# Overlapping the three two-block transform loops on the Vector engine, and reordering the start of the per-super maxima stage

A Trainium2 kernel in raw Bass, reviewed for correctness before it was run.

## The reference

~~~python
import numpy as np
import jax
import jax.numpy as jnp
def _softmax(x, axis=-1):
    return jax.nn.softmax(x, axis=axis)
def _gelu(x):
    return jax.nn.gelu(x, approximate=True)
def _silu(x):
    return jax.nn.silu(x)
def _sigmoid(x):
    return jax.nn.sigmoid(x)
def _layernorm(x, axis=-1, eps=1e-05):
    m = jnp.mean(x, axis=axis, keepdims=True)
    v = jnp.var(x, axis=axis, keepdims=True)
    return (x - m) / jnp.sqrt(v + eps)
def _scatter_add(tgt, idx, src, axis=0):
    return tgt.at[idx].add(src)
def _segment_sum(src, seg, n):
    return jax.ops.segment_sum(src, seg, n)
kernel_name = 'mk_gnn_resnorm_d2_gnn_r8_e57a64'
def setup_inputs(seed: int=0):
    np.random.seed(seed)
    _w = jnp.asarray
    def _rec_inputs():
        import jax
        import jax.numpy as jnp
        _gk = jax.random.key(seed)
        x = -0.0005121 + 1.001 * jax.random.normal(jax.random.fold_in(_gk, 1), (12500, 64), jnp.float32)
        src = jax.random.randint(jax.random.fold_in(_gk, 2), (400000,), 0, 12500, jnp.int32)
        dst = jax.random.randint(jax.random.fold_in(_gk, 3), (400000,), 0, 12500, jnp.int32)
        _o = jnp.argsort(dst, stable=True)
        src = src[_o]
        dst = dst[_o]
        return (x, src, dst)
    x, src, dst = _rec_inputs()
    def _L0_gnn_setup():
        import jax, jax.numpy as jnp
        import numpy as np
        N_NODES = 6250
        NEG_SLOPE = 0.01
        key = jax.random.key(seed)
        ks = jax.random.split(key, 5)
        N, E, D = (N_NODES, 100000, 64)
        x = jax.random.normal(ks[0], (N, D), dtype=jnp.float32)
        edge_index = jax.random.randint(ks[1], (2, E), 0, N, dtype=jnp.int64)
        W1 = jax.random.normal(ks[2], (2 * D, D), dtype=jnp.float32) * (1.0 / np.sqrt(2 * D))
        b1 = jnp.zeros((D,), dtype=jnp.float32)
        W2 = jax.random.normal(ks[3], (D, D), dtype=jnp.float32) * (1.0 / np.sqrt(D))
        b2 = jnp.zeros((D,), dtype=jnp.float32)
        return {'x': x, 'edge_index': edge_index, 'W1': W1, 'b1': b1, 'W2': W2, 'b2': b2}
    _L0_gnn_all = _L0_gnn_setup()
    _L0_gnn_in = {k: v for k, v in _L0_gnn_all.items() if k in ('W1', 'b1', 'W2', 'b2')}
    del _L0_gnn_all
    def _L1_gnn_setup():
        import jax, jax.numpy as jnp
        import numpy as np
        DIM = 64
        HEADS = 4
        N_NODES = 6250
        N_EDGES = 100000
        NEG_SLOPE = 0.2
        key = jax.random.key(seed)
        k1, k2, k3, k4, k5 = jax.random.split(key, 5)
        meta_x = jax.random.normal(k1, (N_NODES, DIM), dtype=jnp.float32)
        meta_edge_index = jax.random.randint(k2, (2, N_EDGES), 0, N_NODES, dtype=jnp.int64)
        glorot = float(np.sqrt(2.0 / (DIM + HEADS * DIM)))
        W = jax.random.normal(k3, (DIM, HEADS * DIM), dtype=jnp.float32) * glorot
        att_src = jax.random.normal(k4, (1, HEADS, DIM), dtype=jnp.float32) * glorot
        att_dst = jax.random.normal(k5, (1, HEADS, DIM), dtype=jnp.float32) * glorot
        bias = jnp.zeros((DIM,), dtype=jnp.float32)
        return {'meta_x': meta_x, 'meta_edge_index': meta_edge_index, 'W': W, 'att_src': att_src, 'att_dst': att_dst, 'bias': bias}
    _L1_gnn_all = _L1_gnn_setup()
    _L1_gnn_in = {k: v for k, v in _L1_gnn_all.items() if k in ('W', 'att_src', 'att_dst', 'bias')}
    del _L1_gnn_all
    return {'x': x, 'src': src, 'dst': dst, 'L0_gnn_W1': _L0_gnn_in['W1'], 'L0_gnn_b1': _L0_gnn_in['b1'], 'L0_gnn_W2': _L0_gnn_in['W2'], 'L0_gnn_b2': _L0_gnn_in['b2'], 'L1_gnn_W': _L1_gnn_in['W'], 'L1_gnn_att_src': _L1_gnn_in['att_src'], 'L1_gnn_att_dst': _L1_gnn_in['att_dst'], 'L1_gnn_bias': _L1_gnn_in['bias']}
def reference(x, src, dst, L0_gnn_W1, L0_gnn_b1, L0_gnn_W2, L0_gnn_b2, L1_gnn_W, L1_gnn_att_src, L1_gnn_att_dst, L1_gnn_bias):
    import jax
    import jax.numpy as jnp
    def _L0_gnn_ref(x, edge_index, W1, b1, W2, b2):
        import jax, jax.numpy as jnp
        import numpy as np
        N_NODES = 6250
        NEG_SLOPE = 0.01
        src = edge_index[0]
        dst = edge_index[1]
        x_i = x[dst]
        x_j = x[src]
        msg_in = jnp.concatenate([x_i, x_j - x_i], axis=-1)
        h = jax.nn.leaky_relu(msg_in @ W1 + b1, NEG_SLOPE)
        h = jax.nn.leaky_relu(h @ W2 + b2, NEG_SLOPE)
        out = jax.ops.segment_sum(h, dst, num_segments=x.shape[0])
        return out
    def _L1_gnn_ref(meta_x, meta_edge_index, W, att_src, att_dst, bias):
        import jax, jax.numpy as jnp
        import numpy as np
        DIM = 64
        HEADS = 4
        N_NODES = 6250
        N_EDGES = 100000
        NEG_SLOPE = 0.2
        N = meta_x.shape[0]
        loops = jnp.arange(N, dtype=meta_edge_index.dtype)
        edge = jnp.concatenate([meta_edge_index, jnp.stack([loops, loops])], axis=1)
        src, dst = (edge[0], edge[1])
        x = (meta_x @ W).reshape(N, HEADS, DIM)
        a_src = jnp.sum(x * att_src, axis=-1)
        a_dst = jnp.sum(x * att_dst, axis=-1)
        logits = a_src[src] + a_dst[dst]
        logits = jax.nn.leaky_relu(logits, NEG_SLOPE)
        seg_max = jax.ops.segment_max(logits, dst, num_segments=N)
        ex = jnp.exp(logits - seg_max[dst])
        seg_sum = jax.ops.segment_sum(ex, dst, num_segments=N)
        alpha = ex / (seg_sum[dst] + 1e-16)
        msg = x[src] * alpha[:, :, None]
        out = jax.ops.segment_sum(msg, dst, num_segments=N)
        return out.mean(axis=1) + bias
    edge_index = jnp.stack([src, dst])
    x = _layernorm(x + _L0_gnn_ref(x, edge_index, L0_gnn_W1, L0_gnn_b1, L0_gnn_W2, L0_gnn_b2), axis=-1)
    x = _layernorm(x + _L1_gnn_ref(x, edge_index, L1_gnn_W, L1_gnn_att_src, L1_gnn_att_dst, L1_gnn_bias), axis=-1)
    return x
_drawn_inputs = setup_inputs
def setup_inputs(seed=0):
    import zlib
    import numpy as np
    out = dict(_drawn_inputs(seed))
    spreads = {'L0_gnn_b1': (0.0, 0.1), 'L0_gnn_b2': (0.0, 0.1), 'L1_gnn_bias': (0.0, 0.1)}
    factors = {'L1_gnn_att_src': 4.224, 'L1_gnn_att_dst': 8.0}
    for name, (base, spread) in spreads.items():
        noise = np.random.default_rng([zlib.crc32(name.encode()), seed]).standard_normal(out[name].shape)
        drawn = base * np.exp(spread * noise) if base else spread * noise
        out[name] = jnp.asarray(drawn.astype(out[name].dtype))
    for name, factor in factors.items():
        out[name] = (out[name] * factor).astype(out[name].dtype)
    return out
~~~

## The kernel before

This version passed the check below.

Parts that the change does not touch are left out, as marked.

~~~python
import concourse.bass as bass
from concourse import mybir
from contextlib import ExitStack
N, E, D, H = 12500, 400000, 64, 4
P = 128
NB = -(-N // P)
LAST = N - (NB - 1) * P
TG = 8
GE = TG * P
GS = 8
TS = TG * GS
NT = E // P
NG = -(-E // GE)
NS = -(-NG // GS)
G = NS * GS
T = G * TG
EP = T * P
XW = D + 1 + H
UW = H * (D + 1)
YW = UW + H + 1
BIG = 2.0 ** 100
STEPS = G + NB - 1
PAST = GS + 3
BF = 3 * D
PADNODE = 1000000
NC = -(-NT // P)
RL = NT - (NC - 1) * P
NU = -(-NC // 4)
NCH = 7
BC = NB // NCH
LN_OPS = 7
EPS = 1e-5
def build(nc, x, src, dst, W1, b1, W2, b2, W, att_src, att_dst, bias, out, q_dram, x_dram, srcT_dram,
          dstT_dram, dst_dram):
    f32, i32, bf16 = mybir.dt.float32, mybir.dt.int32, mybir.dt.bfloat16
    ALU, ACT, AX = mybir.AluOpType, mybir.ActivationFunctionType, mybir.AxisListType
    ds = bass.ds
    ctx = ExitStack()
    with ctx:
        def sb(name, shape, dt=f32):
            return ctx.enter_context(nc.sbuf_tensor(name, shape, dt))
        def sem(name):
            return ctx.enter_context(nc.semaphore(name))
# ... lines 44 to 46 left out
        S = sb("S", [P, 4 * TG, P], bf16)
        ST = sb("ST", [P, TG, P], bf16)
        Y = sb("Y", [P, TG, YW])
        rowD = sb("rowD", [32, GE], i32)
        rowX = sb("rowX", [P, GE + 1])
        rowR = rowX[0:32, :]
        rowA = sb("rowA", [P, GE])
        rowF = rowA[0:32, :]
        idx = sb("idx", [P, 2, TS], i32)
# ... lines 56 to 99 left out
        pu = ctx.enter_context(nc.psum_tensor("pu", [P, 2 * 512], f32))
        ps = [ctx.enter_context(nc.psum_tensor(f"ps{i}", [P, 512], f32)) for i in range(6)]
# ... lines 102 to 126 left out
        gath = [[sem(f"gath{l}{p}") for p in range(2)] for l in range(2)]
        row_in = sem("row_in")
        free_d = sem("free_d")
        gdone = sem("gdone")
        LAGS = [{"rel": 0, "S": 0, "stp0": 0, "stp1": 0, "sts0": 0, "sts1": 0, "z0": 0, "z1": 0, "az0": 0,
# ... lines 132 to 136 left out
        L = [{n: sem(f"l{l}_{n}") for n in LAGS[l]} for l in range(2)]
# ... lines 138 to 163 left out
        def prime(eng, l, names):
            for n in names.split():
                eng.sem_inc(L[l][n], PAST - LAGS[l][n])
        spl = sem("split")
        clean = sem("clean")
# ... lines 169 to 172 left out
        vch = sem("dve_chain")
        tab0, tab1, fin = [{n: sem(f"{t}_{n}") for n in "st tp tc m v".split()}
                           for t in ("tab0", "tab1", "fin")]
        idle = sem("idle")
        x_out = sem("x_out")
        o_out = sem("o_out")
        block = ctx.enter_context(nc.Block())
        def supers(eng, body):
            with eng.Fori(0, NS // 2) as q:
                body(q * 2, q, 0)
                body(q * 2 + 1, q, 1)
            if NS % 2:
                body(NS - 1, NS // 2, 0)
        def apart(eng):
            eng.sem_inc(idle, 1)
        def steps(eng, l, i, first, turn):
            apart(eng)
            with eng.Fori(0, GS) as r:
                g = i * GS + r
                b0 = eng.snap(first, min_val=0, max_val=NB - 1)
                b1 = eng.value_load(Bt[0:1, ds(g + (GS + 1), 1)], min_val=0, max_val=NB - 1)
                with eng.Fori(b0, b1 + 1) as b:
                    turn(Turn(eng, l, eng.snap(g + b), r, b))
                eng.reg_mov(first, b1)
# ... lines 197 to 201 left out
        def _(sp):
# ... lines 203 to 220 left out
            sp.dma_start(dst_dram[E:EP].rearrange("(a c) -> a c", a=2),
                         rowD[0:2, 0:(EP - E) // 2]).then_inc(s["d_out"], 16)
            sp.wait_ge(s["rc"], NU)
            sp.dma_start(srcT_dram[:, :], srcT).then_inc(s["t_out"], 16)
# ... lines 225 to 227 left out
            sp.dma_start(b2q[:, :], b2p[0:1, :, :]).then_inc(s["b2in"], 16)
            sp.wait_ge(tab0["v"], NB // 2 + 1)
            for k in range(3):
                sp.dma_start(q_dram.rearrange("(b p) d -> p b d", p=P)[:, :, k * D:(k + 1) * D],
                             pq[:, :, k, D:2 * D]).then_inc(s["q_out"], 16)
            sp.wait_ge(s["t_out"], 32)
            for l in range(2):
                def chunk(i, q, half):
# ... lines 236 to 239 left out
                    if l:
                        sp.wait_ge(sgv, i * 4 + 1)
                        for h in range(H):
                            sp.dma_start(rowD[h * GS:(h + 1) * GS, :],
                                         dst_dram[ds(i * (GS * GE), GS * GE)].rearrange("(g e) -> g e", g=GS)
                                         ).then_inc(row_in, 16)
                if l:
                    sp.wait_ge(s["d_out"], 32)
                supers(sp, chunk)
                if l == 0:
                    sp.wait_ge(tab1["v"], 2 * (NB // 2) + 1)
                    sp.dma_start(x_dram.rearrange("(b p) d -> p b d", p=P), x1).then_inc(x_out, 16)
            sp.wait_ge(L[1]["acc"], STEPS + PAST)
# ... lines 253 to 258 left out
                         x1[:, 0:NB - 1, 0:D]).then_inc(o_out, 16)
            sp.dma_start(out[(NB - 1) * P:N, :], x1[0:LAST, NB - 1, 0:D]).then_inc(o_out, 16)
            sp.wait_ge(o_out, 32)
        @block.gpsimd
        def _(pool):
            nc.gpsimd.iota(iotaf[:, :], [[1, P]], base=0, channel_multiplier=0,
                           allow_small_or_imprecise_dtypes=True).then_inc(s["cst"], 1)
            nc.gpsimd.iota(blk[:, :], [[P, NB]], base=0, channel_multiplier=0,
                           allow_small_or_imprecise_dtypes=True).then_inc(s["cst"], 1)
            nc.gpsimd.memset(ident[:, :], 0.0).then_inc(s["idn"], 1)
            pool.wait_ge(s["idn"], 1)
            nc.gpsimd.affine_select(out=ident[:, :], in_=ident[:, :], compare_op=ALU.not_equal, fill=1.0,
                                    base=0, pattern=[[-1, P]], channel_multiplier=1).then_inc(s["idn"], 1)
            for l in range(2):
                if l == 0:
                    pool.wait_ge(s["q_out"], 48)
                    pool.wait_ge(s["bt"], 2)
                    pool.wait_ge(s["t_out"], 32)
                else:
                    pool.wait_ge(x_out, 16)
                def gathers(i, q, half):
                    n = q + 1 + (0 if l == 0 else (NS - NS // 2 if half == 0 else NS // 2))
                    pool.wait_ge(idx_in[half], n * 16)
                    gone = pool.value_load(Bt[0:1, ds(i * GS, 1)], min_val=0, max_val=NB - 1)
                    pool.wait_ge(L[l]["y1" if l else "z1"], i * GS + gone + (PAST - GS))
                    apart(pool)
                    for t in range(TS):
                        o = (g1 if l else g0r)[:, half * TS + t, :]
                        nc.gpsimd.indirect_dma_start(
                            o, None, x_dram if l else q_dram,
                            bass.IndirectOffsetOnAxis(ap=idx[:, half, t:t + 1], axis=0)
                        ).then_inc(gath[l][half], 16)
                supers(pool, gathers)
        @block.vector
        def _(dve):
            v = nc.vector
            count = [0]
            def link(ins):
                count[0] += 1
                ins.then_inc(vch, 1)
                dve.wait_ge(vch, count[0])
            link(v.memset(x0[:, NB - 1, :], 0.0))
            link(v.memset(onesb[:, :], 1.0))
            link(v.memset(w2d[:, :], 0.0))
            v.memset(w1[D:D + 1, D:2 * D], 0.0).then_inc(s["clr"], 1)
            v.memset(rowD[:, :], PADNODE).then_inc(s["pad"], 1)
            link(v.memset(st2[:, :, D:D + 1], 1.0))
            link(v.memset(S[:, :, :], 0.0))
            for t in (tab0, tab1, fin):
                dve.sem_inc(t["m"], 1)
                dve.sem_inc(t["v"], 1)
            dve.sem_inc(sgv, 1)
            link(v.memset(srcT[:, NT:T], 0))
            link(v.memset(dstT[:, NT:T], float(PADNODE)))
            dve.wait_ge(s["b_ld"], 16)
            v.memset(Bt[0:1, 0:GS], 0).then_inc(s["bt"], 1)
            link(v.tensor_scalar(Bt[0:1, GS:GS + NG], Bt[0:1, GS:GS + NG], 7, None, ALU.arith_shift_right))
            v.memset(Bt[0:1, GS + NG:GS + G + 1], NB - 1).then_inc(s["bt"], 1)
            for k in range(2):
                dve.wait_ge(s["rows_in"], 32 * (k + 1))
                if k:
                    dve.wait_ge(s["rt"], NU)
                link(v.tensor_copy(rows_f[:, 0:(NC - 1) * P], rows_i[:, 0:(NC - 1) * P]))
                v.tensor_copy(rows_f[0:RL, (NC - 1) * P:NC * P],
                              rows_i[0:RL, (NC - 1) * P:NC * P]).then_inc(s["rf"], 1)
            dve.wait_ge(s["load"], 11 * 16)
            link(v.tensor_tensor(w1[0:D, 0:D], w1[0:D, 0:D], w1[0:D, D:2 * D], ALU.subtract))
            for k in range(2):
                link(v.tensor_tensor(attb[:, k, :], attb[:, k, :], wsb[:, :], ALU.mult))
                link(v.tensor_reduce(va[:, k * H:(k + 1) * H],
                                     attb[:, k, :].rearrange("p (h d) -> p h d", h=H), AX.X, ALU.add))
            link(v.tensor_copy(b2r[:, 1, :].rearrange("p (t d) -> p t d", d=D),
                               b2r[:, 0:1, 0:D].to_broadcast([1, TG, D])))
            link(v.tensor_copy(b2p[:, 0, :], b2r[:, 1, :]))
            link(v.tensor_tensor(b2r[:, 1, :], b2r[:, 1, :], b2p[:, 0, :], ALU.subtract))
            link(v.tensor_copy(b2p[:, 1, :], b2r[:, 1, :]))
            v.tensor_tensor(b2p[:, 2, :], b2r[:, 1, :], b2p[:, 1, :], ALU.subtract).then_inc(s["b2"], 1)
            dve.wait_ge(s["cst"], 2)
            dve.wait_ge(s["idn"], 2)
            link(v.tensor_copy(iota[:, :], iotaf[:, :]))
            v.tensor_copy(identb[:, :], ident[:, :]).then_inc(s["idb"], 1)
            with dve.Fori(0, NB // 2) as k:
                dve.wait_ge(tab0["m"], k + 1)
                v.tensor_copy(st2[:, :, 0:D], x0[:, ds(k * 2, 2), :]).then_inc(tab0["st"], 1)
                dve.wait_ge(tab0["m"], k + 2)
                pv = ps[5][:, 0:4 * D].rearrange("p (b c) -> p b c", b=2)
                def part(n):
                    return pq[:, ds(k * 2, 2), n, :]
                def split(n, ins):
                    ins.then_inc(spl, 1)
                    dve.wait_ge(spl, k * 3 + n)
                split(1, v.tensor_copy(part(0), pv))
                split(2, v.tensor_tensor(res, pv, part(0), ALU.subtract))
                split(3, v.tensor_copy(part(1), res))
                v.tensor_tensor(part(2), res, part(1), ALU.subtract).then_inc(tab0["v"], 1)
            def hv(ap, h):
                return ap[:, h * 4:(h + 1) * 4, :]
            def onehot(k, half, buf):
                k.after("S", 1)
                v.tensor_scalar(rel[:, :], dstc[:, half, ds(k.r * TG, TG)], blk[:, ds(k.b, 1)], None,
                                ALU.subtract).then_inc(L[k.l]["rel"], 1)
                k.after("rel", 0)
                v.tensor_tensor(S[:, ds(buf, TG), :], iota[:, :].unsqueeze(1).to_broadcast([P, TG, P]),
                                rel[:, :].unsqueeze(2).to_broadcast([P, TG, P]),
                                ALU.is_equal).then_inc(L[k.l]["S"], 1)
            blocks = Past(dve, "block", 4, NB - 1)
            def turn0(half):
                m = L[0]
                def turn(k):
                    if k.has(4):
                        b = blocks.back(4 - max(k.tail, 0))
                        k.after("U", 4)
                        k.after("acc", 5)
                        v.tensor_tensor(x0[:, ds(b, 1), :], x0[:, ds(b, 1), :],
                                        ps[6][:, 0:D].unsqueeze(1), ALU.add).then_inc(m["acc"], 1)
                    if k.has(3):
                        k.after("mid", 3)
                        v.tensor_tensor(h2p[:, 2, :], h2, h2p[:, 1, :], ALU.subtract).then_inc(m["lo"], 1)
                    if k.has(0):
                        onehot(k, half, (k.sn % 4) * TG)
                    elif k.has(3):
                        k.after("lo", 3)
                    if k.has(1):
                        for h in range(2):
                            k.after(f"az{h}", 1)
                            v.tensor_tensor(hv(h1, h), ps[4 + h][:, 0:256].rearrange("p (t d) -> p t d", d=D),
                                            hv(az1, h), ALU.max).then_inc(m[f"h{h}"], 1)
                    if k.has(2):
                        k.after("az2", 2)
                        v.tensor_tensor(h2, ps[7][:, :], az2, ALU.max).then_inc(m["h2"], 1)
                        k.after("hi", 2)
                        v.tensor_tensor(h2, h2, h2p[:, 0, :], ALU.subtract).then_inc(m["rest"], 1)
                    if k.has(0):
                        blocks.push(k.b)
                return turn
            first0 = first_block(dve, "first0")
            def steps0(i, q, half):
                dve.wait_ge(dst_in[half], (q + 1) * 16)
                steps(dve, 0, i, first0, turn0(half))
                dve.sem_inc(free_d, 1)
            prime(dve, 0, "rel S h0 h1 h2 rest lo acc")
            dve.sem_inc(free_d, 2)
            for n in (2, 3, 4, 5, 6, 7):
                link(v.memset(ps[n][:, :], 0.0))
            link(v.memset(rowX[:, :], 0.0))
            dve.wait_ge(s["b2in"], 16)
            link(v.memset(Y[:, :, :], 0.0))
            dve.sem_inc(clean, 1)
            supers(dve, steps0)
            tails(dve, 0, turn0(0))
            dve.wait_ge(L[0]["acc"], STEPS + PAST)
            link(v.memset(x1[:, :, D:D + 1], 1.0))
            def norm(first, y, o):
                base = first
                with dve.Fori(0, NCH) as c:
                    yy = y(c)
                    mm = mean[:, ds(c * BC, BC)]
                    vv = var[:, ds(c * BC, BC)]
                    k = [0]
                    def lk(ins):
                        k[0] += 1
                        ins.then_inc(lnv, 1)
                        dve.wait_ge(lnv, c * LN_OPS + (base * NCH * LN_OPS + k[0]))
                    lk(v.tensor_reduce(mm, yy, AX.X, ALU.add))
                    lk(v.tensor_scalar(mm, mm, 1.0 / D, None, ALU.mult))
                    lk(v.tensor_tensor(yy, yy, mm.unsqueeze(2).to_broadcast([P, BC, D]), ALU.subtract))
                    lk(v.tensor_tensor(ln_t, yy, yy, ALU.mult))
                    lk(v.tensor_reduce(vv, ln_t, AX.X, ALU.add))
                    v.tensor_scalar(vv, vv, 1.0 / D, EPS, ALU.mult, ALU.add).then_inc(lna, 1)
                    dve.wait_ge(lna, c * 2 + (base * 2 * NCH + 2))
                    apart(dve)
                    lk(v.reciprocal(vv, vv))
                    lk(v.tensor_tensor(o(c), yy, vv.unsqueeze(2).to_broadcast([P, BC, D]), ALU.mult))
            norm(0, lambda c: x0[:, ds(c * BC, BC), :], lambda c: x1[:, ds(c * BC, BC), 0:D])
            with dve.Fori(0, NB // 2) as k:
                dve.wait_ge(tab1["m"], k + 1)
                v.tensor_copy(st2[:, :, 0:D], x1[:, ds(k * 2, 2), 0:D]).then_inc(tab1["st"], 1)
                dve.wait_ge(tab1["m"], k + 2)
                pv = ps[5][:, 0:4 * H].rearrange("p (b c) -> p b c", b=2)
                v.tensor_copy(x1[:, ds(k * 2, 2), D + 1:XW], pv[:, :, 0:H]).then_inc(tab1["v"], 1)
                v.tensor_copy(adst[:, ds(k * 2, 2), :], pv[:, :, H:2 * H]).then_inc(tab1["v"], 1)
            dve.wait_ge(tab1["v"], 2 * (NB // 2) + 1)
            link(v.tensor_copy(adp[:, :, 0, :], adst[:, :, :]))
            link(v.tensor_tensor(Mx[:, :, :], adst[:, :, :], adp[:, :, 0, :], ALU.subtract))
            link(v.tensor_copy(adp[:, :, 1, :], Mx[:, :, :]))
            link(v.tensor_tensor(adp[:, :, 2, :], Mx[:, :, :], adp[:, :, 1, :], ALU.subtract))
            link(v.tensor_tensor(Mx[:, :, :], x1[:, :, D + 1:XW], adst[:, :, :], ALU.add))
            link(v.scalar_tensor_tensor(Mx[:, :, :], Mx[:, :, :], 0.2, Mx[:, :, :], ALU.mult, ALU.max))
            for h in range(H):
                link(v.tensor_copy(acc[:, :, h, :], x1[:, :, 0:D + 1]))
            link(v.memset(S[:, :, :], 0.0))
            link(v.memset(rowR[:, 0:1], -BIG))
            link(v.memset(rowR[:, GE:GE + 1], -BIG))
            link(v.memset(ps[2][:, :], 0.0))
            link(v.memset(ps[6][:, :], 0.0))
            link(v.memset(ps[7][:, :], 0.0))
            link(v.memset(Y[:, :, :], 0.0))
            link(v.memset(mnew[:, :], 0.0))
            link(v.memset(warm[:, :], 0.0))
            link(v.memset(wb[:, :, :], 0.0))
            link(v.memset(Tm[:, :, :], 0.0))
            prime(dve, 1, "rel S adx zz lz dw y0 y1 nz nl np mnew dd old acc")
            dve.sem_inc(clean, 1)
            def maxima(i, q, half):
                def lk(n, ins):
                    ins.then_inc(dvs, 1)
                    dve.wait_ge(dvs, i * 8 + n)
                dve.wait_ge(row_in, i * (16 * H) + 16 * H)
                lk(1, v.tensor_tensor(rowR[:, 1:GE], rowD[:, 1:GE], rowD[:, 0:GE - 1], ALU.not_equal))
                lk(2, v.tensor_scalar(rowR[:, 1:GE], rowR[:, 1:GE], -BIG, None, ALU.mult))
                dve.wait_ge(gath[1][half], q * (16 * TS) + 16 * TS)
                dve.sem_inc(gdone, 1)
                gt = g1[:, half * TS:(half + 1) * TS, D + 1:XW].rearrange("p (g j) h -> p j h g", j=TG)
                for h in range(H):
                    a = v.tensor_copy(edgeA[:, :, h * GS:(h + 1) * GS], gt[:, :, h, :])
                a.then_inc(sgv, 1)
                dve.wait_ge(sgp, i * 2 + 1)
                for h in range(2):
                    lk(3 + h, v.tensor_tensor_scan(rowF[:, h * 512:h * 512 + 512],
                                                   rowR[:, h * 512:h * 512 + 512], ps[3 + h][0:32, :],
                                                   -BIG if h == 0 else rowF[:, 511:512], ALU.add, ALU.max))
                rowM = rowD[:, :].bitcast(f32)
                v.tensor_tensor_scan(rowM[:, ::-1], rowR[:, 1:GE + 1][:, ::-1], rowF[:, ::-1],
                                     -BIG, ALU.add, ALU.max).then_inc(sgv, 1)
                dve.wait_ge(sgv, i * 4 + 3)
                v.tensor_scalar(rowF[0:GS, :], rowR[0:GS, 1:GE + 1], -1.0, None, ALU.is_lt).then_inc(sgv, 1)
                dve.wait_ge(sgp, i * 2 + 2)
                own = ds(half * TS, TS)
                pm = ps[5][:, 0:TG * 32].rearrange("p (j h g) -> p j h g", j=TG, h=H)
                for h in range(H):
                    a = v.tensor_copy(edgeM[:, own, h].rearrange("p (g j) -> p j g", j=TG), pm[:, :, h, :])
                lk(5, a)
                fl = ps[5][:, 256:256 + TG * GS].rearrange("p (j g) -> p j g", j=TG)
                lk(6, v.tensor_copy(edgeE[:, own, H].rearrange("p (g j) -> p j g", j=TG), fl))
                lk(7, v.tensor_tensor(edgeE[:, own, 0:H], edgeM[:, own, :],
                                      edgeE[:, own, H:H + 1].to_broadcast([P, TS, H]), ALU.mult))
                lk(8, v.tensor_scalar(edgeE[:, own, H].rearrange("p (g j) -> p j g", j=TG), fl, BIG, None,
                                      ALU.mult))
                dve.sem_inc(sgv, 1)
            tiles = Past(dve, "tile", 2, 2 * TS - TG)
            blocks1 = Past(dve, "blk", 4, NB - 1)
            def weigh(k, h, at):
                k.after(f"U{h}", 3)
                rows = slice(h * 4, h * 4 + 4)
                v.tensor_tensor(Y[:, rows, 0:UW].rearrange("p t (h d) -> p t h d", h=H),
                                g1[:, ds(at + h * 4, 4), 0:D + 1].unsqueeze(2).to_broadcast([P, 4, H, D + 1]),
                                wb[:, rows, :].unsqueeze(3).to_broadcast([P, 4, H, D + 1]),
                                ALU.mult).then_inc(L[1][f"y{h}"], 1)
            def turn1(half):
                m = L[1]
                def turn(k):
                    t = max(k.tail, 0)
                    if k.has(2):
                        at = tiles.back(2 - t)
                        k.after("w", 2)
                        weigh(k, 0, at)
                    if k.has(4):
                        ab = acc[:, ds(blocks1.back(4 - t), 1), :, :].rearrange("p b h d -> p (b h) d")
                        k.after("old", 4)
                        k.after("tm", 4)
                        v.tensor_tensor(ab, ab, Tm[:, :, :], ALU.add).then_inc(m["acc"], 1)
                    if k.has(1):
                        here = tiles.back(1)
                        zf = zz[:, :, :, :].rearrange("p a t h -> p (a t h)")
                        k.after("ad", 1)
                        v.tensor_reduce(adx[:, :, :],
# ... lines 525 to 538 left out
                    if k.has(3):
                        k.after("nz", 3)
                        v.scalar_tensor_tensor(nz[:, 1, :], nz[:, 0, :], 0.2, nz[:, 0, :], ALU.mult, ALU.max
                                               ).then_inc(m["nl"], 1)
                    if k.has(1):
                        k.after("zz", 1)
                        v.scalar_tensor_tensor(lz[:, :, :, :].rearrange("p a t h -> p (a t h)"), zf, 0.2, zf,
                                               ALU.mult, ALU.max).then_inc(m["lz"], 1)
                    if k.has(3):
                        k.after("nl", 3)
                        v.scalar_tensor_tensor(nz[:, 2, :], ends[:, UW + H:YW].to_broadcast([P, H]), -BIG,
                                               nz[:, 1, :], ALU.add, ALU.add).then_inc(m["np"], 1)
                    if k.has(1):
                        k.after("lz", 1)
                        v.tensor_tensor(dw[:, :, :], lz[:, 0], lz[:, 1], ALU.subtract).then_inc(m["dw"], 1)
                    if k.has(3):
                        k.after("np", 3)
                        v.tensor_tensor(mnew[:, :].unsqueeze(1), nz[:, 2:3, :], mb, ALU.max
                                        ).then_inc(m["mnew"], 1)
                        k.after("mnew", 3)
                        v.tensor_tensor(dd[:, 0:1, :], mb, mnew[:, :].unsqueeze(1), ALU.subtract)
                        v.tensor_tensor(dd[:, 1, :], nz[:, 2, :], mnew[:, :], ALU.subtract).then_inc(m["dd"], 1)
                    if k.has(0):
                        k.after("sf1", 2)
                        onehot(k, half, (k.sn % 2) * TG)
                    if k.has(2):
                        weigh(k, 1, at)
                    if k.has(3):
                        ab = acc[:, ds(b, 1), :, :].rearrange("p b h d -> p (b h) d")
                        k.after("e", 3)
                        v.tensor_tensor(ab, ab, ee[:, 0, :].unsqueeze(2).to_broadcast([P, H, D + 1]), ALU.mult
                                        ).then_inc(m["old"], 1)
                    if k.has(0):
                        tiles.push(k.r * TG + half * TS)
                        blocks1.push(k.b)
                return turn
            first1 = first_block(dve, "first1")
            def steps1(i, q, half):
                maxima(i, q, half)
                dve.wait_ge(dst_in[half], (q + 1 + (NS - NS // 2 if half == 0 else NS // 2)) * 16)
                steps(dve, 1, i, first1, turn1(half))
                dve.sem_inc(free_d, 1)
            supers(dve, steps1)
            tails(dve, 1, turn1(0))
            dve.wait_ge(L[1]["acc"], STEPS + PAST)
            link(v.tensor_scalar(Mx[:, :, :], acc[:, :, :, D], 1e-16, None, ALU.add))
            link(v.reciprocal(Mx[:, :, :], Mx[:, :, :]))
            link(v.tensor_scalar(Mx[:, :, :], Mx[:, :, :], 1.0 / H, None, ALU.mult))
            link(v.memset(ones[:, :], 1.0))
            o2 = Y[:, 0:2, 0:H * D].rearrange("p t (h d) -> p t h d", h=H)
            with dve.Fori(0, NB // 2) as k:
                dve.wait_ge(fin["m"], k + 1)
                for t in range(2):
                    a = v.tensor_tensor(o2[:, t], acc[:, ds(k * 2 + t, 1), :, 0:D].rearrange("p b h d -> p (b h) d"),
                                        Mx[:, ds(k * 2 + t, 1), :].rearrange("p b h -> p (b h)").unsqueeze(2)
                                        .to_broadcast([P, H, D]), ALU.mult)
                a.then_inc(fin["st"], 1)
                dve.wait_ge(fin["m"], k + 2)
                v.tensor_tensor(x1[:, ds(k * 2, 2), 0:D], x1[:, ds(k * 2, 2), 0:D],
                                ps[6][:, 0:2 * D].rearrange("p (b d) -> p b d", b=2), ALU.add).then_inc(fin["v"], 1)
            dve.wait_ge(fin["v"], NB // 2 + 1)
            norm(1, lambda c: x1[:, ds(c * BC, BC), 0:D], lambda c: x1[:, ds(c * BC, BC), 0:D])
        @block.tensor
        def _(pe):
            t_ = nc.tensor
            pe.wait_ge(s["idn"], 2)
            for k in range(2):
                pe.wait_ge(s["rf"], k + 1)
                for c in range(NC):
                    n = P if c < NC - 1 else RL
                    u, j = k * NU + c // 4, c % 4
                    if j == 0 and u >= 2:
                        pe.wait_ge(s["rc"], u - 1)
                    last = t_.transpose(ps[u % 2][:, j * P:j * P + n], rows_f[0:n, c * P:c * P + P],
                                        ident[0:n, 0:n])
                    if j == 3 or c == NC - 1:
                        last.then_inc(s["rt"], 1)
            pe.wait_ge(s["load"], 11 * 16)
            with pe.Fori(0, NB // 2) as k:
                pe.wait_ge(tab0["st"], k + 1)
                for j in range(2):
                    last = t_.transpose(ps[4][0:D + 1, j * P:j * P + P], st2[:, j, :], ident[:, :])
                last.then_inc(tab0["tp"], 1)
                pe.wait_ge(tab0["tc"], k + 1)
                pe.wait_ge(tab0["v"], k + 1)
                for j in range(2):
                    last = t_.matmul(ps[5][:, j * 2 * D:(j + 1) * 2 * D], stT[:, j, :], w1[:, :],
                                     start=True, stop=True)
                last.then_inc(tab0["m"], 1)
            pe.wait_ge(s["bt"], 2)
            def transposes(k, buf):
                k.after("S", 0)
                hot = S[:, ds(buf, TG), :]
                for h in range(2):
                    k.after(f"sts{h}", 1)
                    o = ps[h][:, 0:2 * P].bitcast(bf16)
                    for t in range(4):
                        last = t_.transpose(o[:, t * P:t * P + P], hot[:, h * 4 + t, :], identb[:, :])
                    last.then_inc(L[k.l][f"stp{h}"], 1)
            def turn0(half):
                m = L[0]
                def turn(k):
                    if k.has(3):
                        buf = ((k.sn + 1) % 4) * TG
                        hot = S[:, ds(buf, TG), :]
                        k.after("lo", 3)
                        for t in range(TG):
                            for j in range(3):
                                last = t_.matmul(ps[6][:, 0:D],
                                                 hot[:, t, :],
# ... lines 649 to 687 left out
            def steps0(i, q, half):
                pe.wait_ge(gath[0][half], q * (16 * TS) + 16 * TS)
                pe.sem_inc(gdone, 1)
                steps(pe, 0, i, first0, turn0(half))
            pe.wait_ge(s["b2in"], 16)
            pe.wait_ge(s["idb"], 1)
            prime(pe, 0, "stp0 stp1 htp0 htp1 z0 z1 U z2")
            pe.sem_inc(gdone, 2)
            pe.wait_ge(clean, 1)
            supers(pe, steps0)
            tails(pe, 0, turn0(0))
            with pe.Fori(0, NB // 2) as k:
                pe.wait_ge(tab1["st"], k + 1)
                apart(pe)
                for j in range(2):
                    last = t_.transpose(ps[4][0:D, j * P:j * P + P], st2[:, j, 0:D], ident[:, :])
                last.then_inc(tab1["tp"], 1)
                pe.wait_ge(tab1["tc"], k + 1)
                pe.wait_ge(tab1["v"], k * 2 + 1)
                for j in range(2):
                    last = t_.matmul(ps[5][:, j * 2 * H:(j + 1) * 2 * H], stT[0:D, j, :], va[:, :], start=True, stop=True)
                last.then_inc(tab1["m"], 1)
            def turns(i):
                pe.wait_ge(sgv, i * 4 + 2)
# ... lines 712 to 714 left out
                last.then_inc(sgp, 1)
                rowM = rowD[:, :].bitcast(f32)
                pe.wait_ge(sgv, i * 4 + 4)
                apart(pe)
# ... lines 719 to 757 left out
            pe.wait_ge(s["wf"], 16 * (H + 1))
            with pe.Fori(0, NB // 2) as k:
                pe.wait_ge(fin["st"], k + 1)
                for j in range(2):
                    for u in range(2):
                        last = t_.transpose(ps[4][:, (j * 2 + u) * P:(j * 2 + u + 1) * P],
                                            Y[:, j, u * P:u * P + P], ident[:, :])
                last.then_inc(fin["tp"], 1)
                pe.wait_ge(fin["tc"], k + 1)
                pe.wait_ge(fin["v"], k + 1)
                for j in range(2):
                    o = ps[6][:, j * D:j * D + D]
                    t_.matmul(o, Sf[:, j * 2, :], wf[:, 0, :], start=True, stop=False)
                    t_.matmul(o, Sf[:, j * 2 + 1, :], wf[:, 1, :], start=False, stop=False)
                    last = t_.matmul(o, ones[:, :], biasr[:, :], start=False, stop=True)
                last.then_inc(fin["m"], 1)
        @block.scalar
        def _(act):
            a_ = nc.scalar
            with nc.allow_non_contiguous_dma(reason="one destination per group"):
                act.dma_start(Bt[0:1, GS:GS + NG], dst.rearrange("(g e) -> g e", e=64)[0::GE // 64, 0:1]
                              .rearrange("g e -> e g")).then_inc(s["b_ld"], 16)
            for k, a in enumerate((src, dst)):
# ... lines 781 to 792 left out
            def copied(m, rows):
                with act.Fori(0, NB // 2) as k:
                    act.wait_ge(m["tp"], k + 1)
                    a_.copy(stT[0:rows, :, :], ps[4][0:rows, 0:2 * P].rearrange("p (a b) -> p a b", a=2)
                            ).then_inc(m["tc"], 1)
            copied(tab0, D + 1)
            act.wait_ge(s["bt"], 2)
            def to_sbuf(k):
# ... lines 801 to 837 left out
            def roots(base):
                with act.Fori(0, NCH) as c:
                    act.wait_ge(lna, c * 2 + (base * 2 * NCH + 1))
                    vv = var[:, ds(c * BC, BC)]
                    a_.activation(vv, vv, ACT.Sqrt).then_inc(lna, 1)
            roots(0)
            copied(tab1, D)
            act_tiles = Past(act, "act_tile", 2, 2 * TS - TG)
            act_blocks = Past(act, "act_block", 3, NB - 1)
# ... lines 847 to 887 left out
            tails(act, 1, turn1(0))
            with act.Fori(0, NB // 2) as k:
                act.wait_ge(fin["tp"], k + 1)
                a_.copy(Sf[:, 0:4, :], ps[4][:, :].rearrange("p (t n) -> p t n", t=4)).then_inc(fin["tc"], 1)
            roots(1)
_IN = ["x", "src", "dst", "L0_gnn_W1", "L0_gnn_b1", "L0_gnn_W2", "L0_gnn_b2", "L1_gnn_W", "L1_gnn_att_src",
       "L1_gnn_att_dst", "L1_gnn_bias"]
def kernel(**inputs):
    import numpy as _np
    import concourse.bacc as _bacc
    from concourse import mybir as _mybir
    from concourse.bass_utils import run_bass_kernel_spmd as _run
    nc = _bacc.Bacc("TRN2", target_bir_lowering=False, num_devices=1)
    f32, i32 = _mybir.dt.float32, _mybir.dt.int32
    arrays, args = {}, []
    for name in _IN:
        a = _np.ascontiguousarray(inputs[name])
        arrays["in_" + name] = a
        args.append(nc.dram_tensor("in_" + name, a.shape, _mybir.dt.from_np(a.dtype), kind="ExternalInput").ap())
    args.append(nc.dram_tensor("out_0", (N, D), f32, kind="ExternalOutput").ap())
    for name, shape, dt in (("q_dram", (NB * P, BF), _mybir.dt.bfloat16), ("x_dram", (NB * P, XW), f32),
                            ("srcT_dram", (P, T), i32), ("dstT_dram", (P, T), f32), ("dst_dram", (EP,), i32)):
        args.append(nc.dram_tensor(name, shape, dt, kind="Internal").ap())
# ... lines 911 to 914 left out
~~~

## The change

The loops for `tab0`, `tab1` and `fin` each ran as a closed round trip: Vector stages two blocks, PE transposes, Scalar copies, PE multiplies, Vector reads the product. A shared helper `passes` now stages pass k+1 as soon as the transposes of pass k have read the staging buffer, so staging overlaps the Scalar copy and the matmul. The starting credit on `m` is dropped because no wait needs it any more. In `maxima`, the gathered scores are copied into `edgeA` and handed to PE before Vector waits for the destination rows, so the PE transposes run beside the run-boundary computation.

~~~diff
--- before.py
+++ after.py
@@ -304,9 +304,8 @@
             v.memset(rowD[:, :], PADNODE).then_inc(s["pad"], 1)
             link(v.memset(st2[:, :, D:D + 1], 1.0))
             link(v.memset(S[:, :, :], 0.0))
             for t in (tab0, tab1, fin):
-                dve.sem_inc(t["m"], 1)
                 dve.sem_inc(t["v"], 1)
             dve.sem_inc(sgv, 1)
             link(v.memset(srcT[:, NT:T], 0))
             link(v.memset(dstT[:, NT:T], float(PADNODE)))
@@ -332,16 +331,24 @@
             link(v.tensor_copy(b2p[:, 0, :], b2r[:, 1, :]))
             link(v.tensor_tensor(b2r[:, 1, :], b2r[:, 1, :], b2p[:, 0, :], ALU.subtract))
             link(v.tensor_copy(b2p[:, 1, :], b2r[:, 1, :]))
             v.tensor_tensor(b2p[:, 2, :], b2r[:, 1, :], b2p[:, 1, :], ALU.subtract).then_inc(s["b2"], 1)
+            def passes(t, give, receive):
+                give(0)
+                with dve.Fori(0, NB // 2 - 1) as k:
+                    dve.wait_ge(t["tp"], k + 1)
+                    give(k + 1)
+                    dve.wait_ge(t["m"], k + 1)
+                    receive(k)
+                dve.wait_ge(t["m"], NB // 2)
+                receive(NB // 2 - 1)
             dve.wait_ge(s["cst"], 2)
             dve.wait_ge(s["idn"], 2)
             link(v.tensor_copy(iota[:, :], iotaf[:, :]))
             v.tensor_copy(identb[:, :], ident[:, :]).then_inc(s["idb"], 1)
-            with dve.Fori(0, NB // 2) as k:
-                dve.wait_ge(tab0["m"], k + 1)
+            def give0(k):
                 v.tensor_copy(st2[:, :, 0:D], x0[:, ds(k * 2, 2), :]).then_inc(tab0["st"], 1)
-                dve.wait_ge(tab0["m"], k + 2)
+            def receive0(k):
                 pv = ps[5][:, 0:4 * D].rearrange("p (b c) -> p b c", b=2)
                 def part(n):
                     return pq[:, ds(k * 2, 2), n, :]
                 def split(n, ins):
@@ -350,8 +357,9 @@
                 split(1, v.tensor_copy(part(0), pv))
                 split(2, v.tensor_tensor(res, pv, part(0), ALU.subtract))
                 split(3, v.tensor_copy(part(1), res))
                 v.tensor_tensor(part(2), res, part(1), ALU.subtract).then_inc(tab0["v"], 1)
+            passes(tab0, give0, receive0)
             def hv(ap, h):
                 return ap[:, h * 4:(h + 1) * 4, :]
             def onehot(k, half, buf):
                 k.after("S", 1)
@@ -429,15 +437,15 @@
                     apart(dve)
                     lk(v.reciprocal(vv, vv))
                     lk(v.tensor_tensor(o(c), yy, vv.unsqueeze(2).to_broadcast([P, BC, D]), ALU.mult))
             norm(0, lambda c: x0[:, ds(c * BC, BC), :], lambda c: x1[:, ds(c * BC, BC), 0:D])
-            with dve.Fori(0, NB // 2) as k:
-                dve.wait_ge(tab1["m"], k + 1)
+            def give1(k):
                 v.tensor_copy(st2[:, :, 0:D], x1[:, ds(k * 2, 2), 0:D]).then_inc(tab1["st"], 1)
-                dve.wait_ge(tab1["m"], k + 2)
+            def receive1(k):
                 pv = ps[5][:, 0:4 * H].rearrange("p (b c) -> p b c", b=2)
                 v.tensor_copy(x1[:, ds(k * 2, 2), D + 1:XW], pv[:, :, 0:H]).then_inc(tab1["v"], 1)
                 v.tensor_copy(adst[:, ds(k * 2, 2), :], pv[:, :, H:2 * H]).then_inc(tab1["v"], 1)
+            passes(tab1, give1, receive1)
             dve.wait_ge(tab1["v"], 2 * (NB // 2) + 1)
             link(v.tensor_copy(adp[:, :, 0, :], adst[:, :, :]))
             link(v.tensor_tensor(Mx[:, :, :], adst[:, :, :], adp[:, :, 0, :], ALU.subtract))
             link(v.tensor_copy(adp[:, :, 1, :], Mx[:, :, :]))
@@ -462,17 +470,17 @@
             def maxima(i, q, half):
                 def lk(n, ins):
                     ins.then_inc(dvs, 1)
                     dve.wait_ge(dvs, i * 8 + n)
-                dve.wait_ge(row_in, i * (16 * H) + 16 * H)
-                lk(1, v.tensor_tensor(rowR[:, 1:GE], rowD[:, 1:GE], rowD[:, 0:GE - 1], ALU.not_equal))
-                lk(2, v.tensor_scalar(rowR[:, 1:GE], rowR[:, 1:GE], -BIG, None, ALU.mult))
                 dve.wait_ge(gath[1][half], q * (16 * TS) + 16 * TS)
                 dve.sem_inc(gdone, 1)
                 gt = g1[:, half * TS:(half + 1) * TS, D + 1:XW].rearrange("p (g j) h -> p j h g", j=TG)
                 for h in range(H):
                     a = v.tensor_copy(edgeA[:, :, h * GS:(h + 1) * GS], gt[:, :, h, :])
                 a.then_inc(sgv, 1)
+                dve.wait_ge(row_in, i * (16 * H) + 16 * H)
+                lk(1, v.tensor_tensor(rowR[:, 1:GE], rowD[:, 1:GE], rowD[:, 0:GE - 1], ALU.not_equal))
+                lk(2, v.tensor_scalar(rowR[:, 1:GE], rowR[:, 1:GE], -BIG, None, ALU.mult))
                 dve.wait_ge(sgp, i * 2 + 1)
                 for h in range(2):
                     lk(3 + h, v.tensor_tensor_scan(rowF[:, h * 512:h * 512 + 512],
                                                    rowR[:, h * 512:h * 512 + 512], ps[3 + h][0:32, :],
@@ -585,18 +593,18 @@
             link(v.reciprocal(Mx[:, :, :], Mx[:, :, :]))
             link(v.tensor_scalar(Mx[:, :, :], Mx[:, :, :], 1.0 / H, None, ALU.mult))
             link(v.memset(ones[:, :], 1.0))
             o2 = Y[:, 0:2, 0:H * D].rearrange("p t (h d) -> p t h d", h=H)
-            with dve.Fori(0, NB // 2) as k:
-                dve.wait_ge(fin["m"], k + 1)
+            def give2(k):
                 for t in range(2):
                     a = v.tensor_tensor(o2[:, t], acc[:, ds(k * 2 + t, 1), :, 0:D].rearrange("p b h d -> p (b h) d"),
                                         Mx[:, ds(k * 2 + t, 1), :].rearrange("p b h -> p (b h)").unsqueeze(2)
                                         .to_broadcast([P, H, D]), ALU.mult)
                 a.then_inc(fin["st"], 1)
-                dve.wait_ge(fin["m"], k + 2)
+            def receive2(k):
                 v.tensor_tensor(x1[:, ds(k * 2, 2), 0:D], x1[:, ds(k * 2, 2), 0:D],
                                 ps[6][:, 0:2 * D].rearrange("p (b d) -> p b d", b=2), ALU.add).then_inc(fin["v"], 1)
+            passes(fin, give2, receive2)
             dve.wait_ge(fin["v"], NB // 2 + 1)
             norm(1, lambda c: x1[:, ds(c * BC, BC), 0:D], lambda c: x1[:, ds(c * BC, BC), 0:D])
         @block.tensor
         def _(pe):
~~~

## The check

The check is the build for the chip, then a run in the instruction-level simulator with its race detector on. The run must end, and the outputs must be finite and agree with the reference within bounds. The ways it can end:

A. it passes
B. a data race: two accesses to the same memory (SBUF, PSUM or DRAM) that nothing orders, a PSUM bank conflict among them
C. a semaphore race: a wait that different increments can meet, or an increment or clear that is not ordered with a wait and can change what the wait sees
D. deadlock or hang: instructions wait on each other for ever, whether the build finds the cycle, the simulator stops, or the run times out
E. NaN or inf turns up in an output or on the way
F. wrong values: finite, but they differ from the reference by more than the check allows
G. a read of memory that was never written or still holds another tile's data, or an access out of bounds
H. the build refuses the kernel: no space, an operand or instruction that the hardware rules do not allow, or a check of the builder such as low-precision accumulation
I. the chip stops the program with an error

## The review, before the run

Constants: NB = 98, so NB // 2 = 49 passes. NS = 49, GS = 8, H = 4, TS = 64.

**Counts in `passes`.** `give(0)`, 48 loop trips and a tail make 49 gives and 49 receives.
- `m` starts at 0. Vector waits for k+1 in the loop and 49 at the end, and PE increments it 49 times.
- `v` keeps its credit of 1. `tab0` and `fin` reach 50, which matches `NB // 2 + 1`.
- `tab1` adds two per pass. PE waits for `k * 2 + 1`, which means receive(k-1) is complete. The final value is 99, as SP and Vector expect.
- `spl` reaches 144 in the loop, and the tail with k = 48 waits for 145 to 147.
- No visible wait on `m` outside the helper assumes the old credit.

**Progress.** At trip k Vector waits for `tp` >= k+1. That needs give(k), issued one trip earlier. It then waits for `m` >= k+1, which needs Scalar's `tc` and `v` >= k+1, and receive(k-1) is already done. There is no cycle. No semaphore can run a pass ahead of its waiter.

**st2, and Y in `fin`.** give(k+1) overwrites the staging buffer after `dve.wait_ge(t["tp"], k + 1)`. That increment sits on the last transpose of pass k, so both reads are finished. The ones column of `st2` is not touched by a give.

**ps[4].** Transposes k+1 follow PE's own `pe.wait_ge(tab0["tc"], k + 1)` in pass k, so Scalar has finished reading. `tab1` and `fin` have the same wait.

**stT, and Sf in `fin`.** This is the real new dependence. Scalar's copy k+1 may now follow matmul k without Vector having waited for `m` in between. It waits for `tp` >= k+2, set by transposes issued after matmul k on PE. The Trainium skill's TensorE page says matmuls finish in program order, so matmul k has read its operand. The old kernel already relied on a later increment covering earlier instructions, as every `last.then_inc` does.

**ps[5] and ps[6].** Matmul k waits for `v`, hence for receive(k-1). Receive k waits for `m`. While Vector reads one of these banks, PE and Scalar use ps[4], a different bank.

**res.** Receive k+1 rewrites it after `m` >= k+2. That matmul waited for `v` >= k+2, set by the last reader of `res` in receive k.

**First gives.** The old first wait was met by Vector's own credit and ordered nothing. `x0`, `x1`, `Mx` and `acc` are ready through `link`, `lk`, the load wait and the `acc` wait.

**Indices.** `(k + 1) * 2` ends at 96, and 96 + 2 = 98. The `fin` index ends at 97. `ds` with a Python integer already occurs in the last body of `supers`.

**maxima, `sgv`.** Each super still adds four, in the same order: `edgeA`, `rowM`, the flags, the closing `sem_inc`. PE's `i * 4 + 2` and `i * 4 + 4` and SP's `i * 4 + 1` keep their meaning. SP reloads `rowD` for i+1 only at 4(i+1)+1, after PE's second `sgp` for i.

**maxima, data.** The `edgeA` copies need only the gather, and its wait stays in front of them. The previous reader of `edgeA` was waited for through `sgp`. `rowR` is still computed after `row_in` and chained by `dvs` before the scan. `edgeA` cannot share bytes with `rowR`, because the old order would then have destroyed `rowR`. PE writes ps[3] and ps[4] earlier, but the two moved operations touch only SBUF.

**maxima, progress.** SP issues the index load before the row load in a chunk. The gather therefore never waits for rows of the same super. `gdone` arrives earlier, but still after the gather that frees `idx[half]`.

**Numerics.** Operations, operands and dtypes are unchanged.

**Least trust.** The reuse of `stT`/`Sf` rests on PE order alone, and the declarations of `res` and `stT` are not shown. If they shared storage, receive k would race with Scalar's copy k+1. Nothing visible suggests that they do.

A 87%, B 5%, C 2%, D 2%, E 0.5%, F 1.5%, G 0.5%, H 1%, I 0.5%.
Forecast: A

## The result

The version passed the check.

## Which parts matter

Each of these was run through the same check:

- the change without its part at lines 466 to 475 (from `dve.wait_ge(row_in, i * (16 * H) + 16 * H)`) of the kernel before: passed the check

## Why

The check passed, and so did the version without the reordering in `maxima`. So the `passes` loops hold with either order in `maxima`. The reordering with the old loops was not run.

**The credit on `m`.** In the old loop, Vector waited for `k + 1`, staged, then waited for `k + 2`. The credit met the first wait at k = 0, and the second wait meant that matmul k was finished. In `passes`, `dve.wait_ge(t["m"], k + 1)` stands before `receive(k)`, and `m` starts at 0. PE adds one per pass, so the value k+1 again means that matmul k is done. Had the credit stayed, the wait at k = 0 would have been met before any matmul. Vector would then have read ps[5] or ps[6] with nothing ordering it after PE's write (not run).

**The number of passes.** NB is 98, so each loop has 49 passes. `give(0)` and 48 trips stage 49 times. 48 trips and the tail receive 49 times, and PE's loops run 49 times. A Fori to `NB // 2` would have staged k = 49, which starts at block 98, past the end (not run). The `spl` waits in the tail are 145 to 147, after 144 increments in the loop.

**Staging buffers.** `dve.wait_ge(t["tp"], k + 1)` precedes `give(k + 1)`. The `tp` increment is on the last transpose of pass k, so `st2`, or `Y` in `fin`, has been read. Staging above that wait would have let Vector overwrite the operand of a running transpose (not run).

**stT and Sf.** Here the order now comes from another place. Before, `st` for pass k+1 came after Vector had seen matmul k finish, so Scalar's copy k+1 came after it too. Now `give(k + 1)` may come before matmul k ends. Copy k+1 still waits for `tp` >= k+2, and PE issues those transposes after matmul k. The Trainium skill's TensorE page says that matmuls complete in program order, so matmul k has read its operand by then. The race detector raised no objection. Had PE's loop issued transposes k+1 before matmul k, this order would be lost (not run).

**Product banks.** Matmul k waits for `v` >= k+1 (`k * 2 + 1` in `tab1`), which credit and receive(k-1) supply. Vector reads ps[5] or ps[6] while PE and Scalar go on in ps[4], another tensor of one full bank. `res` is rewritten in receive(k+1) only after `m` >= k+2. That matmul waited for the `v` increment of the last reader of `res`.

**maxima.** The `edgeA` copies need only the gather, and `dve.wait_ge(gath[1][half], q * (16 * TS) + 16 * TS)` still precedes them. The comparison of `rowD` still follows the `row_in` wait, and `lk(1)` and `lk(2)` still precede the scan. `sgv` keeps four increments per super in the same order, so waits at `i * 4 + 1`, `i * 4 + 2` and `i * 4 + 4` keep their meaning. `row_in` is raised by SP's row loads, and SP starts those for super i only after the closing increment of super i-1. Delaying that wait removes no protection from `rowD`.

**What is not settled.** The declarations of `stT`, `res`, `edgeA` and `ps[6]`, and part of PE's and SP's `maxima` code, are not printed. The pass shows that no race or cycle was met there, but not by which line. No run shows whether either part saves time.

## On a chip

The reuse of `stT` and `Sf` rests on PE finishing matmul k before the transposes of pass k+1, which the Trainium skill's TensorE page supports for trn2. The DMA queues and the engines' real timing were not tried on a chip, and nothing shown covers a chip run.

## The review in hindsight

The forecast was right. The step that decided it was "This is the real new dependence": it saw that Scalar's copy k+1 no longer follows Vector's wait on `m`, and closed the place through `tp` >= k+2 and PE's program order. The counts (49 gives, 49 receives, `m` from 0, `spl` to 147) closed the semaphore arithmetic of the loops.

Two smaller steps were thinner than they read. The argument on sharing covered `edgeA` with `rowR`, but not `edgeA` with `rowD`. The old order would have tolerated the second sharing, since `rowD` had been read by then. Printed lines close it: `edgeA` receives a copy from all P partitions of `g1`, and `rowD = sb("rowD", [32, GE], i32)` has 32.

"SP issues the index load before the row load in a chunk" is stated flatly, though the index load is among the lines left out. The passing run agrees with the claim that no cycle forms there. Naming `stT` and `res` as least trusted, with the condition under which they would race, was fair.

## What to carry to other kernels

When a closed round trip between engines is turned into an overlapped one, recount each starting credit: a credit that met a harmless first wait may stand in for a real result once the wait guards a read. For each buffer, look for orderings that went through the removed wait and find what replaces them, such as a wait on the increment of a later matmul, since PE completes matmuls in program order. Count gives, receives and producer trips separately, the peeled first and last ones included. When a wait is moved later, check what else is ordered by it besides the operation it now stands in front of.
